# A change to a kernel

A Trainium2 kernel in Tile. Each change is traced through the code before it is run; then its result is given, and at the end why.

## The inputs

From the reference program:

~~~python
kernel_name = 'mk_decoder_postln_d1_seqx_r4_1c490b'
~~~

The reference program's inputs, by name, type and shape:

~~~text
x: float32 [16, 256, 512]
fside_S2_0: float32 [256]
ctx_2048: float32 [16, 256, 512]
L0_attn_w_norm: float32 [512]
L0_attn_W_in: float32 [2576, 512]
L0_attn_w_conv: float32 [1024, 1, 4]
L0_attn_dt_bias: float32 [16]
L0_attn_A_log: float32 [16]
L0_attn_W_h2i: float32 [1024, 16]
L0_attn_W_out: float32 [512, 1024]
L0_xattn_k: float32 [32, 512]
L0_ffn_W: float32 [512, 512]
L0_ffn_b: float32 [512]
L0_ffn_lora_A: float32 [8, 16, 512]
L0_ffn_lora_B: float32 [8, 512, 16]
L0_ffn_gate_w: float32 [8, 512]
L0_ffn_gate_b: float32 [8]
~~~

## The kernel

This version passes the check below.

~~~python
from contextlib import ExitStack
import concourse.bass as bass
import concourse.tile as tile
from concourse import mybir
from concourse.masks import make_identity
from concourse._compat import with_exitstack
F32 = mybir.dt.float32
AF = mybir.ActivationFunctionType
ALU = mybir.AluOpType
AX = mybir.AxisListType
PSUM = bass.MemoryType.PSUM
P = 128
B, S, D = 16, 256, 512
KD = D // P
NTOK = B * S
DI = 1024
NI = DI // P
H1, NST = 16, 16
HT = H1 * NST // P
HH = P // NST
RMS_EPS = 1.1920929e-07
LN_EPS = 1e-05
GT = 512
TT = GT // P
GB = GT // S
NH = 8
HX = S // NH
NL = D // P
NE, R = 8, 16
ER = NE * R
def layer_norm_stats(nc, pool, nhalf, src, tag):
    st = pool.tile([P, 6], F32, tag=f"st_{tag}", name=f"st_{tag}")
    nc.vector.bn_stats(st, src)
    mv = pool.tile([P, 2], F32, tag=f"mv_{tag}", name=f"mv_{tag}")
    nc.vector.bn_aggr(mv, st)
    ve = pool.tile([P, 1], F32, tag=f"ve_{tag}", name=f"ve_{tag}")
    nc.vector.tensor_scalar_add(ve, mv[:, 1:2], LN_EPS)
    rs = pool.tile([P, 1], F32, tag=f"rs_{tag}", name=f"rs_{tag}")
    nc.gpsimd.tensor_tensor(rs, ve, nhalf[:, 0:1], ALU.pow)
    return mv, rs
@with_exitstack
def decoder_kernel(
    ctx: ExitStack,
    tc: tile.TileContext,
    x,
    xT,
    ctxT,
    skip,
    toep,
    w_norm,
    Wxi,
    Wz,
    Wbc,
    WdtT,
    w_conv,
    dt_bias,
    A_log,
    Wh2iT,
    WoutT,
    WffnT,
    b_ffn,
    WglT,
    gate_b,
    loraB,
    out,
):
    nc = tc.nc
    const = ctx.enter_context(tc.tile_pool(name="const", bufs=1))
    ident = const.tile([P, P], F32, name="ident")
    make_identity(nc, ident)
    nhalf = const.tile([P, TT], F32, name="nhalf")
    nc.gpsimd.memset(nhalf, -0.5)
    ctx.enter_context(tc.manual_schedule())
    dram = ctx.enter_context(tc.tile_pool(name="dram", bufs=1, space=bass.MemoryType.DRAM))
    SH = S // P
    first = [dram.tile([B, P, D], F32, name=f"first{i}") for i in range(SH)]
    wp = ctx.enter_context(tc.tile_pool(name="w", bufs=1))
    big = ctx.enter_context(tc.tile_pool(name="big", bufs=2))
    q2 = ctx.enter_context(tc.tile_pool(name="q2", bufs=2))
    q3 = ctx.enter_context(tc.tile_pool(name="q3", bufs=3))
    ps_t = ctx.enter_context(tc.tile_pool(name="ps_t", bufs=2, space=PSUM))
    ps_s = ctx.enter_context(tc.tile_pool(name="ps_s", bufs=2, space=PSUM))
    def load_h(h):
        T = q2.tile([P, D], F32, tag="T", name="T")
        nc.sync.dma_start(T, toep[h])
        cT = q3.tile([P, NL, P], F32, tag="cT", name="cT")
        nc.sync.dma_start(cT, ctxT[h].rearrange("(c p) t -> p c t", p=P))
        return T, cT
    def load_v(h):
        vn = q3.tile([P, D], F32, tag="vn", name="vn", bufs=1)
        sh, hs = divmod(h, P // NH)
        nc.sync.dma_start(vn, first[sh][:, hs * NH : (hs + 1) * NH, :])
        return vn
    def turned_v(vn):
        tr = ps_t.tile([P, NL, P], F32, tag="tr", name="tr")
        for lc in range(NL):
            nc.tensor.transpose(tr[:, lc, :], vn[:, lc * P : (lc + 1) * P], ident)
        vT = q2.tile([P, NL, P], F32, tag="vT", name="vT")
        nc.scalar.copy(vT, tr)
        return vT
    def new_kv():
        return big.tile([P, NL, B, NH, NH], F32, tag="big", name="kv")
    def products(vT, cT, kv, mb):
        nc.vector.tensor_tensor(
            kv[:, mb],
            vT[:, mb].rearrange("p (b i) -> p b i", i=NH).unsqueeze(2)
            .to_broadcast([P, B, NH, NH]),
            cT[:, mb].rearrange("p (b j) -> p b j", j=NH).unsqueeze(3)
            .to_broadcast([P, B, NH, NH]),
            ALU.mult,
        )
    with ExitStack() as s1:
        w1 = s1.enter_context(tc.tile_pool(name="w1", bufs=1))
        xp = s1.enter_context(tc.tile_pool(name="x1", bufs=2 * TT))
        p1 = s1.enter_context(tc.tile_pool(name="p1", bufs=1))
        p2 = s1.enter_context(tc.tile_pool(name="p2", bufs=2))
        gp = s1.enter_context(tc.tile_pool(name="gp", bufs=NI))
        ps_mm = s1.enter_context(tc.tile_pool(name="ps_mm", bufs=4, space=PSUM))
        xg = x.rearrange("b (c p) d -> (b c) p d", p=P)
        xTg = xT.rearrange("(k p) n -> p k n", p=P)
        NG = NTOK // GT
        def load_x(g):
            xs = []
            for t in range(TT):
                xt = xp.tile([P, D], F32, tag="xt", name="xt")
                nc.sync.dma_start(xt, xg[g * TT + t])
                xs.append(xt)
            return xs
        xnT = p1.tile([P, KD, GT], F32, name="xnT")
        Xs = {
            "11": xnT[:, 0:2, 0:S],
            "12": xnT[:, 0:2, S:],
            "21": xnT[:, 2:4, 0:S],
            "22": xnT[:, 2:4, S:],
        }
        XT = p1.tile([P, 4, 2, S], F32, name="XT")
        for i in range(4):
            Xs[f"T{i + 1}"] = XT[:, i]
        def load_xT(g, queue):
            queue.dma_start(xnT, xTg[:, :, g * GT : (g + 1) * GT])
        A11, A12, A22, S3, S1, S2, S4 = range(7)
        def token_sums(eng):
            eng.tensor_tensor(Xs["T1"], Xs["12"], Xs["11"], ALU.subtract)
            eng.tensor_tensor(Xs["T2"], Xs["22"], Xs["T1"], ALU.subtract)
            eng.tensor_tensor(Xs["T3"], Xs["22"], Xs["12"], ALU.subtract)
            eng.tensor_tensor(Xs["T4"], Xs["21"], Xs["T2"], ALU.subtract)
        def weight_sums(eng, w, p):
            eng.tensor_tensor(w[:, p, S1], w[:, p, S3], w[:, p, A22], ALU.add)
            eng.tensor_tensor(w[:, p, S2], w[:, p, S1], w[:, p, A11], ALU.subtract)
            eng.tensor_tensor(w[:, p, S3], w[:, p, A11], w[:, p, S3], ALU.subtract)
            eng.tensor_tensor(w[:, p, S4], w[:, p, A12], w[:, p, S2], ALU.subtract)
        xs_next = load_x(0)
        wn = wp.tile([P, KD], F32, name="wn")
        nc.scalar.dma_start(wn, w_norm.rearrange("(k p) -> p k", p=P))
        load_xT(0, nc.scalar)
        w_xi = big.tile([P, NI // 2, 7, 2, P], F32, tag="big", name="w_xi")
        for p in range(NI // 2):
            nc.sync.dma_start(w_xi[:, p, 0:4], Wxi[:, p])
        wc = w1.tile([P, NI, 4], F32, name="wc")
        nc.scalar.dma_start(wc, w_conv.rearrange("(c p) o k -> p c (o k)", p=P))
        w_dt = w1.tile([P, KD, 2 * H1], F32, name="w_dt")
        nc.scalar.dma_start(w_dt, WdtT.rearrange("(k p) t -> p k t", p=P))
        dtb = w1.tile([P, H1], F32, name="dtb")
        nc.sync.dma_start(dtb, dt_bias.partition_broadcast(P))
        expA = w1.tile([P, H1], F32, name="expA")
        nc.sync.dma_start(expA, A_log.partition_broadcast(P))
        w_z = big.tile([P, NI // 2, 7, 2, P], F32, tag="big", name="w_z")
        for p in range(NI // 2):
            nc.sync.dma_start(w_z[:, p, 0:4], Wz[:, p])
        w_bc = w1.tile([P, 2, 7, 2, P], F32, name="w_bc")
        nc.sync.dma_start(w_bc[:, :, 0:4], Wbc)
        w_h = w1.tile([P, 2, P], F32, name="w_h")
        nc.gpsimd.memset(w_h, 0.0)
        for q in range(4):
            nc.sync.dma_start(
                w_h[32 * q : 32 * q + H1],
                Wh2iT.rearrange("h (cc q i) -> q h cc i", q=4, i=P)[q],
            )
        w_o = w1.tile([P, NI, D], F32, name="w_o")
        nc.sync.dma_start(w_o, WoutT.rearrange("(c p) d -> p c d", p=P))
        xis = [p1.tile([P, GB, S + 3], F32, name=f"xi{i}") for i in range(4)]
        for t in xis:
            nc.gpsimd.memset(t[:, :, 0:3], 0.0)
        mean = w1.tile([P, 2, NST], F32, name="mean")
        nc.gpsimd.memset(mean, 0.0)
        nc.gpsimd.memset(mean[0:64, 0, :], 1.0 / 64)
        nc.gpsimd.memset(mean[64:128, 1, :], 1.0 / 64)
        sel = w1.tile([P, HT, 4, 2 * H1], F32, name="sel")
        nc.gpsimd.memset(sel, 0.0)
        def bank():
            return ps_mm.tile([P, 512], F32, tag="mm", name="mm")
        def product(ps, w, p, a, b, start=False, stop=False, upon=False):
            for kc in range(2):
                nc.tensor.matmul(
                    ps,
                    w[:, p, a, kc, :],
                    Xs[b][:, kc, :],
                    start=start and kc == 0,
                    stop=stop and kc == 1,
                    skip_group_check=upon,
                )
        count = [0]
        def first_products(w, p):
            third = count[0] % 3 == 2
            count[0] += 1
            al, be = [
                ps_s.tile([P, 512], F32, tag="s", name="s") if third else bank() for _ in range(2)
            ]
            product(al[:, 0:S], w, p, A11, "11", start=True)
            product(al[:, S:], w, p, S2, "T2", stop=True)
            product(be[:, 0:S], w, p, S1, "T1", start=True)
            product(be[:, S:], w, p, S3, "T3", stop=True)
            return al, be
        def first_sums(al, be, to):
            u = p2.tile([P, S], F32, tag="u", name="u", bufs=3)
            nc.scalar.copy(u, al[:, 0:S])
            nc.vector.tensor_tensor(u, u, al[:, S:], ALU.add)
            nc.vector.tensor_tensor(to[3], u, be[:, S:], ALU.add)
            nc.vector.tensor_tensor(to[3], to[3], be[:, 0:S], ALU.add)
            return u
        def last_products(al, be, w, p):
            product(al[:, 0:S], w, p, A12, "21", upon=True)
            product(be[:, 0:S], w, p, S4, "22", upon=True)
            product(be[:, S:], w, p, A22, "T4", upon=True)
        def last_sums(al, be, u, to, func):
            nc.scalar.activation(to[0], al[:, 0:S], func)
            nc.vector.tensor_tensor(to[1], u, be[:, 0:S], ALU.add)
            nc.vector.tensor_tensor(to[2], u, be[:, S:], ALU.add)
        def rms(xs):
            ss = p2.tile([P, TT], F32, tag="ss", name="ss")
            for t in range(TT):
                sq = p2.tile([P, D], F32, tag="acc", name="sq", bufs=6)
                nc.scalar.activation(sq, xs[t], AF.Square, accum_out=ss[:, t : t + 1])
            ms = p2.tile([P, TT], F32, tag="ms", name="ms")
            nc.vector.tensor_scalar(ms, ss, 1.0 / D, RMS_EPS, ALU.mult, ALU.add)
            rstd = p2.tile([P, TT], F32, tag="rstd", name="rstd")
            nc.gpsimd.tensor_tensor(rstd, ms, nhalf, ALU.pow)
            return rstd
        def along_tokens(rstd):
            ps = ps_t.tile([P, GT], F32, tag="tr", name="rt")
            for t in range(TT):
                nc.tensor.matmul(
                    ps[:, t * P : (t + 1) * P],
                    rstd[:, t : t + 1].to_broadcast([P, P]),
                    ident,
                    start=True,
                    stop=True,
                )
            return ps
        def normed(rt):
            for kc in range(KD):
                nc.vector.scalar_tensor_tensor(
                    xnT[:, kc, :], xnT[:, kc, :], wn[:, kc : kc + 1], rt, ALU.mult, ALU.mult
                )
        bcs = [P, TT, H1]
        def dt_heads():
            d32 = ps_t.tile([P, P], F32, tag="tr", name="d32")
            for kc in range(KD):
                for q in range(TT):
                    nc.tensor.matmul(
                        d32[32 * q : 32 * (q + 1), :],
                        w_dt[:, kc, :],
                        xnT[:, kc, q * P : (q + 1) * P],
                        start=(kc == 0),
                        stop=(kc == KD - 1),
                    )
            dsb = p1.tile([P, P], F32, tag="dsb", name="dsb")
            nc.scalar.copy(dsb, d32)
            return dsb
        def widened(src, ht):
            wide = p2.tile([P, TT, HH, NST], F32, tag="wide", name="wide")
            nc.gpsimd.tensor_copy(
                wide,
                src[:, :, ht * HH : (ht + 1) * HH]
                .unsqueeze(3)
                .to_broadcast([P, TT, HH, NST]),
            )
            return wide
        def small(name):
            return p1.tile(bcs, F32, tag=name, name=name)
        def decays(dsb):
            dtok = ps_t.tile([P, TT, 2 * H1], F32, tag="tr", name="dtok")
            nc.tensor.transpose(dtok.rearrange("p t h -> p (t h)"), dsb, ident)
            dt, ab, e = small("dt"), small("ab"), small("e")
            nc.vector.tensor_tensor(
                dt, dtok[:, :, 0:H1], dtb.unsqueeze(1).to_broadcast(bcs), ALU.add
            )
            nc.vector.tensor_scalar(ab, dt, -1.0, None, ALU.mult)
            nc.vector.tensor_tensor(ab, ab, dt, ALU.max)
            nc.scalar.activation(e, ab, AF.Exp, scale=-1.0)
            yield
            u1, lg = small("u1"), small("lg")
            nc.vector.tensor_scalar_add(u1, e, 1.0)
            nc.scalar.activation(lg, u1, AF.Ln)
            yield
            same = small("same")
            nc.vector.tensor_scalar(same, u1, 1.0, None, ALU.is_equal)
            nc.vector.tensor_tensor(lg, lg, same, ALU.add)
            nc.vector.tensor_scalar_add(u1, u1, -1.0)
            nc.vector.tensor_tensor(u1, u1, same, ALU.add)
            nc.vector.reciprocal(u1, u1)
            nc.vector.tensor_tensor(lg, lg, u1, ALU.mult)
            nc.vector.tensor_tensor(lg, lg, e, ALU.mult)
            nc.vector.tensor_scalar(dt, dt, 0.0, None, ALU.max)
            nc.vector.tensor_tensor(dt, dt, lg, ALU.add)
            dA = small("dA")
            nc.vector.tensor_tensor(dA, dt, expA.unsqueeze(1).to_broadcast(bcs), ALU.mult)
            nc.scalar.activation(dA, dA, AF.Exp, scale=-1.0)
            dts[:] = [dt, dA]
            wides[:] = [widened(dt, 0), widened(dA, 0)]
            yield
        dts, wides = [], []
        def spread(wide):
            ps = ps_t.tile([P, GT], F32, tag="tr", name="bc")
            for t in range(TT):
                nc.tensor.transpose(
                    ps[:, t * P : (t + 1) * P],
                    wide[:, t].rearrange("p h n -> p (h n)"),
                    ident,
                )
            return ps
        for ht in range(HT):
            for q in range(4):
                nc.vector.tensor_reduce(
                    sel[:, ht, q, ht * HH : (ht + 1) * HH],
                    ident.rearrange("p (h n) -> p h n", n=NST),
                    AX.X,
                    ALU.add,
                )
        weight_sums(nc.vector, w_xi, 0)
        weight_sums(nc.vector, w_xi, 1)
        normed(along_tokens(rms(xs_next)))
        token_sums(nc.vector)
        weight_sums(nc.vector, w_xi, 2)
        weight_sums(nc.vector, w_xi, 3)
        nc.scalar.activation(expA, expA, AF.Exp)
        for p in range(NI // 2):
            weight_sums(nc.gpsimd, w_z, p)
        for p in range(2):
            weight_sums(nc.gpsimd, w_bc, p)
        heads = {}
        for g in range(NG):
            xs = xs_next
            more = g + 1 < NG
            if more:
                xs_next = load_x(g + 1)
            else:
                loaded = [load_h(0), load_h(1)]
            accs, zs, silus = [], [], []
            def places(kind, p):
                if kind == "x":
                    two = [t[:, :, 3:] for t in (xis[2 * p % 4], xis[2 * p % 4 + 1])]
                    return [t[:, b, :] for t in two for b in range(GB)]
                if kind == "z":
                    two = [gp.tile([P, GT], F32, tag="zs", name="zs") for _ in range(2)]
                    zs.extend(two)
                else:
                    two = [p2.tile([P, GT], F32, tag=kind, name=kind) for _ in range(2)]
                    (Bs if kind == "b" else Cs).extend(two)
                return [t[:, b * S : (b + 1) * S] for t in two for b in range(GB)]
            Bs, Cs = [], []
            def mixed(c):
                xi = xis[c % 4]
                acc = p2.tile([P, GB, S], F32, tag="acc", name="acc", bufs=6)
                nc.vector.tensor_scalar(acc, xi[:, :, 3:], wc[:, c, 3:4], None, ALU.mult)
                for k in range(2, -1, -1):
                    nc.vector.scalar_tensor_tensor(
                        acc, xi[:, :, k : k + S], wc[:, c, k : k + 1], acc, ALU.mult, ALU.add
                    )
                accs.append(acc)
                silus.append(acc)
            def head_means(ht):
                xm = ps_t.tile([P, GT], F32, tag="tr", name="xm")
                for q in range(4):
                    nc.tensor.matmul(
                        xm[32 * q : 32 * (q + 1), :],
                        mean.rearrange("p h n -> p (h n)"),
                        accs[4 * ht + q].rearrange("p b s -> p (b s)"),
                        start=True,
                        stop=True,
                    )
                m = p2.tile([P, GT], F32, tag="acc", name="m", bufs=6)
                nc.scalar.copy(m, xm)
                return m
            def states(ht, m, dtS, dAS):
                nc.vector.tensor_tensor(m, m, dtS, ALU.mult)
                nc.vector.tensor_tensor(Bs[ht], Bs[ht], m, ALU.mult)
                for b in range(GB):
                    one = Bs[ht][:, b * S : (b + 1) * S]
                    nc.vector.tensor_tensor_scan(
                        one, dAS[:, b * S : (b + 1) * S], one, 0.0, ALU.mult, ALU.add
                    )
            def outputs(ht):
                nc.vector.tensor_tensor(Bs[ht], Bs[ht], Cs[ht], ALU.mult)
            kinds = {"x": w_xi, "z": w_z, "b": w_bc, "c": w_bc}
            order = [("x", 0), ("z", 0), ("x", 1), ("x", 2), ("z", 1), ("x", 3)]
            if g == 0:
                order = [("x", 0), ("x", 1), ("z", 0), ("x", 2), ("z", 1), ("x", 3)]
            order += [("b", 0), ("c", 1), ("z", 2), ("z", 3)]
            before = None
            def finish_products():
                kind, p, al, be, u, to = before
                last_products(al, be, kinds[kind], p)
            def finish_sums():
                kind, p, al, be, u, to = before
                last_sums(al, be, u, to, AF.Silu if kind == "z" else AF.Copy)
                ready, silus[:] = silus[:], []
                for acc in ready:
                    nc.scalar.activation(acc, acc, AF.Silu)
                if kind == "x":
                    mixed(2 * p)
                    mixed(2 * p + 1)
                if kind == "z":
                    nc.scalar.activation(to[1], to[1], AF.Silu)
                    nc.scalar.activation(zs[2 * p + 1], zs[2 * p + 1], AF.Silu)
            for i, (kind, p) in enumerate(order):
                if i == 6:
                    ms = [head_means(0)]
                if i == 7:
                    spreads = [spread(w) for w in wides]
                    wides = [widened(d, 1) for d in dts]
                al, be = first_products(kinds[kind], p)
                if i == 8:
                    ms.append(head_means(1))
                    dtS = spread(wides[0])
                if i == 9:
                    yps = ps_t.tile([P, GT], F32, tag="tr", name="yps")
                    for ht in range(HT):
                        nc.tensor.matmul(
                            yps,
                            sel[:, ht].rearrange("p q h -> p (q h)"),
                            Bs[ht],
                            start=(ht == 0),
                            stop=(ht == HT - 1),
                        )
                if before is not None:
                    finish_products()
                if i == 8:
                    dAS = spread(wides[1])
                to = places(kind, p)
                u = first_sums(al, be, to)
                if before is not None:
                    finish_sums()
                if i == 7:
                    states(0, ms[0], *spreads)
                if i == 8:
                    outputs(0)
                    states(1, ms[1], dtS, dAS)
                    outputs(1)
                    if more:
                        rstd = rms(xs_next)
                if i == 9:
                    yT = p2.tile([P, GT], F32, tag="wide", name="yT")
                    nc.scalar.copy(yT, yps)
                before = (kind, p, al, be, u, to)
                if g == 0:
                    if i == 1:
                        parts = decays(dt_heads())
                    if 1 <= i <= 3:
                        next(parts)
            def spread_heads(cc):
                pss = []
                for q in range(4):
                    ps = bank()
                    nc.tensor.matmul(
                        ps,
                        w_h[32 * q : 32 * (q + 1), cc, :],
                        yT[32 * q : 32 * (q + 1), :],
                        start=True,
                        stop=True,
                    )
                    pss.append(ps)
                return pss
            def gated(cc, pss):
                for q in range(4):
                    z = zs[4 * cc + q]
                    nc.vector.tensor_tensor(z, z, pss[q], ALU.mult)
            finish_products()
            pss = spread_heads(0)
            finish_sums()
            gated(0, pss)
            gated(1, spread_heads(1))
            if more:
                load_xT(g + 1, nc.sync)
                rt = along_tokens(rstd)
            for n, t in enumerate(range(TT) if more else (0, 2, 1, 3)):
                ps = bank()
                for c in range(NI):
                    nc.tensor.matmul(
                        ps,
                        zs[c][:, t * P : (t + 1) * P],
                        w_o[:, c, :],
                        start=(c == 0),
                        stop=(c == NI - 1),
                    )
                    if not more and n == 3 and c == 3:
                        heads["vT"] = turned_v(heads["vn"].pop(0))
                        heads["vn"] = [load_v(1)]
                if not more and n == 3:
                    heads["kv"] = new_kv()
                    for mb in range(NL):
                        products(heads["vT"], loaded[0][1], heads["kv"], mb)
                if more and n == 1:
                    parts = decays(dt_heads())
                r = xs[t]
                nc.vector.scalar_tensor_tensor(r, r, 2.0, ps, ALU.mult, ALU.add)
                mv, rs = layer_norm_stats(nc, p2, nhalf, r, "a")
                nc.vector.tensor_scalar(r, r, mv[:, 0:1], rs, ALU.subtract, ALU.mult)
                bi, sh = divmod(g * TT + t, SH)
                nc.sync.dma_start(first[sh][bi], r)
                if more and n == 0:
                    normed(rt)
                    token_sums(nc.gpsimd)
                if more and n > 0:
                    next(parts)
                if not more and n == 1:
                    heads["vn"] = [load_v(0)]
                if g == 0 and n == 0:
                    skip_bc = wp.tile([P, S], F32, name="skip_bc")
                    nc.sync.dma_start(skip_bc, skip.partition_broadcast(P))
                    w_gl = wp.tile([P, KD, NE + ER], F32, name="w_gl")
                    nc.sync.dma_start(w_gl, WglT.rearrange("(k p) e -> p k e", p=P))
                    w_f = wp.tile([P, KD, D], F32, name="w_f")
                    nc.sync.dma_start(w_f, WffnT.rearrange("(k p) o -> p k o", p=P))
                    w_lb = wp.tile([ER, D], F32, name="w_lb")
                    nc.sync.dma_start(w_lb, loraB)
                    b_bc = wp.tile([P, D], F32, name="b_bc")
                    nc.sync.dma_start(b_bc, b_ffn.partition_broadcast(P))
                    gb_bc = wp.tile([P, NE], F32, name="gb_bc")
                    nc.sync.dma_start(gb_bc, gate_b.partition_broadcast(P))
                    tri = wp.tile([P, NE, NE], F32, name="tri")
                    nc.gpsimd.memset(tri, 0.0)
                    for e in range(1, NE):
                        nc.gpsimd.memset(tri[:, e, 0:e], 1.0)
                    share = wp.tile([P, P], F32, name="share")
                    nc.gpsimd.memset(share, 1.0 / D)
            if g == 1:
                for kc in range(KD):
                    own = w_f[:, kc, kc * P : (kc + 1) * P]
                    nc.vector.tensor_tensor(own, own, ident, ALU.add)
                for w, cols in ((w_f, D), (w_gl, NE + ER)):
                    ps = bank()
                    for kc in range(KD):
                        nc.tensor.matmul(
                            ps[:, 0:cols],
                            share,
                            w[:, kc, :],
                            start=(kc == 0),
                            stop=(kc == KD - 1),
                        )
                    for kc in range(KD):
                        nc.vector.tensor_tensor(
                            w[:, kc, :], w[:, kc, :], ps[:, 0:cols], ALU.subtract
                        )
    with ExitStack() as s2:
        p2 = s2.enter_context(tc.tile_pool(name="r2", bufs=2, reuse_waits="tile"))
        ps_y = s2.enter_context(
            tc.tile_pool(name="ps_y", bufs=2, space=PSUM, reuse_waits="tile")
        )
        full = [P, NL * B, NH]
        def skip_sums(h, vT, cT):
            cf = cT.rearrange("p c (b i) -> p (c b) i", i=NH)
            vf = vT.rearrange("p c (b i) -> p (c b) i", i=NH)
            sk = p2.tile(full, F32, tag="sk", name="sk")
            nc.gpsimd.tensor_tensor(
                sk,
                cf,
                skip_bc[:, h * NH : (h + 1) * NH].unsqueeze(1).to_broadcast(full),
                ALU.mult,
            )
            nc.gpsimd.tensor_tensor(sk, sk, vf, ALU.mult)
            ws = p2.tile([P, NL * B], F32, tag="ws", name="ws")
            nc.vector.tensor_reduce(ws, sk, AX.X, ALU.add)
            return ws
        def skip_and_residual(vT, cT, ws):
            cf = cT.rearrange("p c (b i) -> p (c b) i", i=NH)
            vf = vT.rearrange("p c (b i) -> p (c b) i", i=NH)
            o = p2.tile([P, NL, P], F32, tag="o", name="o")
            of = o.rearrange("p c (b i) -> p (c b) i", i=NH)
            nc.gpsimd.tensor_tensor(of, cf, ws.unsqueeze(2).to_broadcast(full), ALU.mult)
            nc.gpsimd.tensor_tensor(of, of, vf, ALU.add)
            return o
        def convolve(T, kv, lb):
            kvf = kv.rearrange("p c b j i -> p c (b j i)")
            y = ps_y.tile([P, 2, 512], F32, tag="y", name="y")
            for half in range(2):
                for mb in range(lb + 1):
                    nc.tensor.matmul(
                        y[:, half, :],
                        T[:, (lb - mb) * P : (lb - mb + 1) * P],
                        kvf[:, mb, half * 512 : (half + 1) * 512],
                        start=(mb == 0),
                        stop=(mb == lb),
                    )
            return y
        def contract(y, cT, red, lb):
            pr = p2.tile([P, P, NH], F32, tag="pr", name="pr")
            nc.vector.tensor_tensor(
                pr.rearrange("p (b j) i -> p b j i", j=NH),
                y.rearrange("p a (b j i) -> p (a b) j i", j=NH, i=NH),
                cT[:, lb].rearrange("p (b i) -> p b i", i=NH).unsqueeze(2)
                .to_broadcast([P, B, NH, NH]),
                ALU.mult,
            )
            nc.vector.tensor_reduce(red[:, lb], pr, AX.X, ALU.add)
        def centred_squares(src, total, tag):
            nm = p2.tile([P, 1], F32, tag=f"nm_{tag}", name=f"nm_{tag}")
            nc.gpsimd.tensor_scalar(nm, total, -1.0 / D, None, ALU.mult)
            sq = p2.tile([P, D], F32, tag="sq", name="sq")
            var = p2.tile([P, 1], F32, tag=f"var_{tag}", name=f"var_{tag}")
            nc.scalar.activation(sq, src, AF.Square, bias=nm, accum_out=var)
            rs = p2.tile([P, 1], F32, tag=f"rs_{tag}", name=f"rs_{tag}")
            nc.gpsimd.tensor_scalar(var, var, 1.0 / D, LN_EPS, ALU.mult, ALU.add)
            nc.gpsimd.tensor_tensor(rs, var, nhalf[:, 0:1], ALU.pow)
            return nm, rs
        def transposed(src):
            tr = ps_t.tile([P, KD, P], F32, tag="tr", name="tr")
            for kc in range(KD):
                nc.tensor.transpose(tr[:, kc, :], src[kc], ident)
            return tr
        def gates(gl, rs):
            lg = p2.tile([P, NE], F32, tag="lg", name="lg")
            nc.vector.scalar_tensor_tensor(lg, gl[:, 0:NE], rs, gb_bc, ALU.mult, ALU.add)
            nm = p2.tile([P, 1], F32, tag="nm", name="nm")
            nc.vector.tensor_reduce(nm, lg, AX.X, ALU.max, negate=True)
            ex = p2.tile([P, NE], F32, tag="ex", name="ex")
            nc.scalar.activation(ex, lg, AF.Exp, bias=nm)
            sq = [P, NE, NE]
            own = lg.unsqueeze(2).to_broadcast(sq)
            other = lg.unsqueeze(1).to_broadcast(sq)
            cmp = p2.tile([P, NE, 2, NE], F32, tag="cmp", name="cmp")
            nc.vector.tensor_tensor(cmp[:, :, 1, :], other, own, ALU.is_equal)
            nc.vector.tensor_tensor(cmp[:, :, 0, :], other, own, ALU.is_gt)
            nc.vector.tensor_tensor(cmp[:, :, 1, :], cmp[:, :, 1, :], tri, ALU.mult)
            rank = p2.tile([P, NE], F32, tag="rank", name="rank")
            nc.vector.tensor_reduce(rank, cmp, AX.XY, ALU.add)
            den = p2.tile([P, 1], F32, tag="den", name="den")
            nc.vector.scalar_tensor_tensor(
                ex, rank, 1.5, ex, ALU.is_lt, ALU.mult, accum_out=den
            )
            nc.vector.reciprocal(den, den)
            xa = p2.tile([P, NE, R], F32, tag="xa", name="xa")
            nc.vector.scalar_tensor_tensor(
                xa,
                gl[:, NE:].rearrange("p (e r) -> p e r", r=R),
                den,
                ex.unsqueeze(2).to_broadcast([P, NE, R]),
                ALU.mult,
                ALU.mult,
            )
            return xa
        def finish(h, base, rs):
            x3 = p2.tile([P, D], F32, tag="x3", name="x3")
            total = p2.tile([P, 1], F32, tag="sum_c", name="sum_c")
            nc.vector.scalar_tensor_tensor(
                x3, base, rs, b_bc, ALU.mult, ALU.add, accum_out=total
            )
            nm, rs = centred_squares(x3, total, "c")
            nb = p2.tile([P, 1], F32, tag="nb", name="nb")
            nc.gpsimd.tensor_tensor(nb, nm, rs, ALU.mult)
            res = p2.tile([P, D], F32, tag="res", name="res")
            nc.scalar.activation(res, x3, AF.Identity, bias=nb, scale=rs)
            nc.sync.dma_start(out[h * P : (h + 1) * P, :], res)
        vT_next, kv_next, vns = heads["vT"], heads["kv"], heads["vn"]
        ws_next = skip_sums(0, vT_next, loaded[0][1])
        last = None
        for h in range(HX + 1):
            on, nxt, ff = h < HX, h + 1 < HX, last is not None
            if on:
                (T, cT), vT, kv, ws = loaded[0], vT_next, kv_next, ws_next
                loaded = loaded[1:]
                if h + 2 < HX:
                    loaded.append(load_h(h + 2))
                red = p2.tile([P, NL, P], F32, tag="red", name="red")
                if nxt:
                    vT_next = turned_v(vns.pop(0))
                    if h + 2 < HX:
                        vns.append(load_v(h + 2))
                y = convolve(T, kv, 3)
            if ff:
                o_f, red_f, y0_f, cT_f = last
                contract(y0_f, cT_f, red_f, 0)
                nc.vector.tensor_tensor(o_f, o_f, red_f, ALU.add)
            if on:
                o = skip_and_residual(vT, cT, ws)
                if nxt:
                    cT_n = loaded[0][1]
                    kv_next = new_kv()
                    products(vT_next, cT_n, kv_next, 0)
                    products(vT_next, cT_n, kv_next, 1)
                contract(y, cT, red, 3)
            if ff:
                tr = transposed([o_f[:, lc, :] for lc in range(NL)])
                src = tr.rearrange("p c l -> p (c l)")
                sq = p2.tile([P, D], F32, tag="sq", name="sq")
                total = p2.tile([P, 1], F32, tag="sum_b", name="sum_b")
                nc.scalar.activation(sq, src, AF.Identity, accum_out=total)
                _, rs = centred_squares(src, total, "b")
                gl = ps_s.tile([P, NE + ER], F32, tag="s", name="gl")
                for kc in range(KD):
                    nc.tensor.matmul(
                        gl, o_f[:, kc, :], w_gl[:, kc, :], start=(kc == 0), stop=(kc == KD - 1)
                    )
            if on:
                y = convolve(T, kv, 2)
                if nxt:
                    products(vT_next, cT_n, kv_next, 2)
            if ff:
                xa = gates(gl, rs)
                base = ps_s.tile([P, D], F32, tag="s", name="base")
                for kc in range(KD):
                    nc.tensor.matmul(
                        base, o_f[:, kc, :], w_f[:, kc, :], start=(kc == 0), stop=False
                    )
            if on:
                contract(y, cT, red, 2)
                y = convolve(T, kv, 1)
            if nxt:
                products(vT_next, cT_n, kv_next, 3)
                ws_next = skip_sums(h + 1, vT_next, cT_n)
            if ff:
                xat = ps_s.tile([ER, P], F32, tag="s", name="xat")
                nc.tensor.transpose(xat, xa.rearrange("p e r -> p (e r)"), ident)
                xaT = p2.tile([ER, P], F32, tag="xaT", name="xaT")
                nc.scalar.copy(xaT, xat)
            if on:
                contract(y, cT, red, 1)
                y = convolve(T, kv, 0)
            if ff:
                nc.tensor.matmul(base, xaT, w_lb, start=False, stop=True)
                finish(h - 1, base, rs)
            last = (o, red, y, cT) if on else None
def kernel(**inputs):
    import numpy as np
    import concourse.bacc as bacc
    from concourse.bass_utils import run_bass_kernel_spmd
    a = {n: np.asarray(v) for n, v in inputs.items()}
    k = a["L0_xattn_k"]
    kpad = np.zeros((HX, P + D), k.dtype)
    kpad[:, P:] = k
    rows = np.arange(D)[None, :] - np.arange(P)[:, None]
    toep = kpad[:, np.where(rows < 0, 0, rows + P)]
    W_in = a["L0_attn_W_in"]
    def pairs(w):
        w = w.reshape(-1, 2, P, 2, 2, P).transpose(5, 0, 1, 3, 4, 2)
        return np.stack([w[:, :, 0, 0], w[:, :, 0, 1], w[:, :, 1, 1], w[:, :, 1, 0]], axis=2)
    lora_A = a["L0_ffn_lora_A"].reshape(ER, D)
    given = {
        "x": a["x"],
        "xT": a["x"].reshape(NTOK, D).T,
        "ctxT": a["ctx_2048"].reshape(B, HX, NH, D).transpose(1, 3, 0, 2).reshape(HX, D, P),
        "skip": a["fside_S2_0"],
        "toep": toep,
        "w_norm": a["L0_attn_w_norm"],
        "Wxi": pairs(W_in[DI : 2 * DI]),
        "Wz": pairs(W_in[0:DI]),
        "Wbc": pairs(W_in[2 * DI + H1 :]),
        "WdtT": W_in[2 * DI : 2 * DI + 2 * H1].T,
        "w_conv": a["L0_attn_w_conv"],
        "dt_bias": a["L0_attn_dt_bias"],
        "A_log": a["L0_attn_A_log"],
        "Wh2iT": a["L0_attn_W_h2i"].T,
        "WoutT": a["L0_attn_W_out"].T,
        "WffnT": a["L0_ffn_W"].T,
        "b_ffn": a["L0_ffn_b"],
        "WglT": np.concatenate([a["L0_ffn_gate_w"], lora_A], axis=0).T,
        "gate_b": a["L0_ffn_gate_b"],
        "loraB": a["L0_ffn_lora_B"].transpose(0, 2, 1).reshape(ER, D),
    }
    nc = bacc.Bacc("TRN2", target_bir_lowering=False, num_devices=1)
    arrays, args = {}, []
    for name, v in given.items():
        v = np.ascontiguousarray(v)
        arrays[f"in_{name}"] = v
        args.append(
            nc.dram_tensor(f"in_{name}", v.shape, mybir.dt.from_np(v.dtype), kind="ExternalInput").ap()
        )
    args.append(nc.dram_tensor("out_0", (NTOK, D), F32, kind="ExternalOutput").ap())
    with tile.TileContext(nc) as tc:
        decoder_kernel(tc, *args)
    r = run_bass_kernel_spmd(nc, [arrays], core_ids=[0])
    got = r.results[0]["out_0"].reshape(HX, B, NH, D)
    return np.ascontiguousarray(got.transpose(1, 0, 2, 3)).reshape(B, S, D)
~~~

## The check

Each version is built for the chip and then run in the instruction-level simulator with its race detector on. The run must end, and the outputs must be finite and agree with the reference within bounds. A version can fail by a data race, a semaphore race, a deadlock, NaN or inf, wrong values, a read of memory that it has not written, or a refusal by the build. The simulator fills memory that was never written with NaN and refuses most reads of bytes that still belong to an earlier tile. Tile gives a tile its slot at its first write; tiles of one tag take their slots in the order in which the code first writes them, while other ready work may be reordered; a deadlock over slots is found when the kernel is built.

## Change 1, to the kernel above

~~~diff
--- before.py
+++ after.py
@@ -80,12 +80,14 @@
     q3 = ctx.enter_context(tc.tile_pool(name="q3", bufs=3))
     ps_t = ctx.enter_context(tc.tile_pool(name="ps_t", bufs=2, space=PSUM))
     ps_s = ctx.enter_context(tc.tile_pool(name="ps_s", bufs=2, space=PSUM))
-    def load_h(h):
+    def load_T(h):
         T = q2.tile([P, D], F32, tag="T", name="T")
         nc.sync.dma_start(T, toep[h])
+        return T
+    def load_c(h):
         cT = q3.tile([P, NL, P], F32, tag="cT", name="cT")
         nc.sync.dma_start(cT, ctxT[h].rearrange("(c p) t -> p c t", p=P))
-        return T, cT
+        return cT
     def load_v(h):
         vn = q3.tile([P, D], F32, tag="vn", name="vn", bufs=1)
         sh, hs = divmod(h, P // NH)
@@ -199,10 +201,7 @@
                     stop=stop and kc == 1,
                     skip_group_check=upon,
                 )
-        count = [0]
-        def first_products(w, p):
-            third = count[0] % 3 == 2
-            count[0] += 1
+        def first_products(w, p, third):
             al, be = [
                 ps_s.tile([P, 512], F32, tag="s", name="s") if third else bank() for _ in range(2)
             ]
@@ -327,12 +326,11 @@
                     AX.X,
                     ALU.add,
                 )
-        weight_sums(nc.vector, w_xi, 0)
-        weight_sums(nc.vector, w_xi, 1)
         normed(along_tokens(rms(xs_next)))
+        weight_sums(nc.gpsimd, w_xi, 0)
         token_sums(nc.vector)
-        weight_sums(nc.vector, w_xi, 2)
-        weight_sums(nc.vector, w_xi, 3)
+        for p in range(1, NI // 2):
+            weight_sums(nc.vector, w_xi, p)
         nc.scalar.activation(expA, expA, AF.Exp)
         for p in range(NI // 2):
             weight_sums(nc.gpsimd, w_z, p)
@@ -345,7 +343,7 @@
             if more:
                 xs_next = load_x(g + 1)
             else:
-                loaded = [load_h(0), load_h(1)]
+                Ts, cTs = [load_T(0), load_T(1)], [load_c(0), load_c(1)]
             accs, zs, silus = [], [], []
             def places(kind, p):
                 if kind == "x":
@@ -419,7 +417,7 @@
                 if i == 7:
                     spreads = [spread(w) for w in wides]
                     wides = [widened(d, 1) for d in dts]
-                al, be = first_products(kinds[kind], p)
+                al, be = first_products(kinds[kind], p, i % 3 == 0)
                 if i == 8:
                     ms.append(head_means(1))
                     dtS = spread(wides[0])
@@ -475,14 +473,13 @@
                 for q in range(4):
                     z = zs[4 * cc + q]
                     nc.vector.tensor_tensor(z, z, pss[q], ALU.mult)
+            pss = spread_heads(0)
             finish_products()
-            pss = spread_heads(0)
             finish_sums()
             gated(0, pss)
             gated(1, spread_heads(1))
             if more:
                 load_xT(g + 1, nc.sync)
-                rt = along_tokens(rstd)
             for n, t in enumerate(range(TT) if more else (0, 2, 1, 3)):
                 ps = bank()
                 for c in range(NI):
@@ -499,7 +496,7 @@
                 if not more and n == 3:
                     heads["kv"] = new_kv()
                     for mb in range(NL):
-                        products(heads["vT"], loaded[0][1], heads["kv"], mb)
+                        products(heads["vT"], cTs[0], heads["kv"], mb)
                 if more and n == 1:
                     parts = decays(dt_heads())
                 r = xs[t]
@@ -509,7 +506,7 @@
                 bi, sh = divmod(g * TT + t, SH)
                 nc.sync.dma_start(first[sh][bi], r)
                 if more and n == 0:
-                    normed(rt)
+                    normed(along_tokens(rstd))
                     token_sums(nc.gpsimd)
                 if more and n > 0:
                     next(parts)
@@ -662,20 +659,18 @@
             nc.scalar.activation(res, x3, AF.Identity, bias=nb, scale=rs)
             nc.sync.dma_start(out[h * P : (h + 1) * P, :], res)
         vT_next, kv_next, vns = heads["vT"], heads["kv"], heads["vn"]
-        ws_next = skip_sums(0, vT_next, loaded[0][1])
+        ws_next = skip_sums(0, vT_next, cTs[0])
         last = None
         for h in range(HX + 1):
             on, nxt, ff = h < HX, h + 1 < HX, last is not None
             if on:
-                (T, cT), vT, kv, ws = loaded[0], vT_next, kv_next, ws_next
-                loaded = loaded[1:]
-                if h + 2 < HX:
-                    loaded.append(load_h(h + 2))
+                T, cT, vT, kv, ws = Ts.pop(0), cTs.pop(0), vT_next, kv_next, ws_next
                 red = p2.tile([P, NL, P], F32, tag="red", name="red")
                 if nxt:
                     vT_next = turned_v(vns.pop(0))
                     if h + 2 < HX:
                         vns.append(load_v(h + 2))
+                        cTs.append(load_c(h + 2))
                 y = convolve(T, kv, 3)
             if ff:
                 o_f, red_f, y0_f, cT_f = last
@@ -684,7 +679,7 @@
             if on:
                 o = skip_and_residual(vT, cT, ws)
                 if nxt:
-                    cT_n = loaded[0][1]
+                    cT_n = cTs[0]
                     kv_next = new_kv()
                     products(vT_next, cT_n, kv_next, 0)
                     products(vT_next, cT_n, kv_next, 1)
@@ -726,6 +721,8 @@
             if on:
                 contract(y, cT, red, 1)
                 y = convolve(T, kv, 0)
+                if h + 2 < HX:
+                    Ts.append(load_T(h + 2))
             if ff:
                 nc.tensor.matmul(base, xaT, w_lb, start=False, stop=True)
                 finish(h - 1, base, rs)
~~~

### Trace

1. The diff, hunk by hunk.
 - `load_h` becomes `load_T` (q2, tag `T`, 2 slots) and `load_c` (q3, tag `cT`, 3 slots).
 - `first_products` takes `third` as an argument and the counter is removed. This decides between `ps_s` tag `s` (2 banks) and `ps_mm` tag `mm` (4 banks).
 - `weight_sums` for `w_xi` pair 0 moves to gpsimd after `normed`; pairs 1 to 3 run on vector after `token_sums`.
 - The last group fills `Ts` and `cTs`.
 - The call passes `i % 3 == 0`.
 - `spread_heads(0)` moves ahead of `finish_products()`, taking four `mm` banks.
 - `along_tokens(rstd)` moves from before the output loop to inside `n == 0` (`ps_t`, tag `tr`).
 - `products`, `skip_sums` and `cT_n` read `cTs[0]`.
 - In the head loop, `load_c(h + 2)` comes after `load_v(h + 2)`, and `load_T(h + 2)` after `convolve(T, kv, 0)`.

2. Names. Does any use of `loaded`, `load_h` or `count` survive? Uses of `loaded` were the last-group fill, `products` at n == 3, `skip_sums(0, ...)`, the unpacking at the top of the head loop with `loaded = loaded[1:]` and `loaded.append(load_h(h + 2))` below it, and `cT_n`. All of them are rewritten. `count` was read only in `first_products`. No stale name remains.

3. List indices, HX = 32. Before h = 0, `Ts` = [T0, T1] and `cTs` = [c0, c1].
 - h = 0: pops T0 and c0; appends c2, giving `cTs` = [c1, c2]. `cT_n` = c1, which is head h+1. At the end T2 is appended, `Ts` = [T1, T2].
 - h = 15: pops T15 and c15; `cT_n` = c16; appends c17 and T17.
 - h = 30: pops T30 and c30; h + 2 = 32 appends nothing; `cT_n` = c31.
 - h = 31: pops T31 and c31, both lists end empty; `nxt` is false, so `cTs[0]` is not read.
 - h = 32: `on` is false, nothing is popped.
 The append of c sits under `if nxt`, and h + 2 < 32 implies `nxt`, so no load is skipped. Heads and buffers match.

4. Slots of `T`. T(h+2) takes the slot of T(h). Its DMA is now written after `y = convolve(T, kv, 0)`, the last read of T(h). The sync queue then waits on the tensor engine's convolutions of head h. Do those convolutions wait on anything behind that load on sync? Later on sync come `out[...]` in `finish(h - 1)`, `load_v(h + 3)` and `load_c(h + 3)`. The convolutions of head h need T(h), loaded two iterations earlier, and kv(h), built in the previous iteration. Nothing behind the load is needed, so no cycle forms here.

5. Slots of `cT`. Three slots; c(h+2) reuses that of c(h-1). The last read of c(h-1) is `contract(y0_f, cT_f, red_f, 0)`, written after `load_c(h + 2)` in iteration h. Can that hang? The contract needs y0 of head h-1, from the previous iteration's convolve, and red_f. Neither depends on a sync DMA behind this one. Before it on sync is now `load_v(h + 2)`, whose single `vn` slot frees when `turned_v` of head h+1 has transposed it; those transposes are written just above. Their `tr` slot depends on earlier iterations. Sync therefore stalls only until vector reaches the contract, and vector does not wait for sync there. c(h+2) is first read in iteration h+1. This closes as well.

6. Banks under `i % 3 == 0`. `s` takes i = 0, 3, 6, 9; `mm` takes i = 1, 2, 4, 5, 7, 8. A pair opened at i is completed at i+1 by `finish_products` and `finish_sums`.
 - i = 1 and 2 fill four `mm` banks.
 - i = 3 takes `s`, whose i = 0 pair was finished at i = 1.
 - i = 4 takes the pair of i = 1, finished at i = 2; the pair of i = 2 was finished at i = 3.
 - i = 7 takes the pair of i = 4, finished at i = 5; i = 8 takes the pair of i = 5, finished at i = 6.
 - i = 9 takes `s`, the pair of i = 6, finished at i = 7.
 - The next group's i = 0 also takes `s`, right after i = 9. Does this collide? The pair of i = 9 is finished by the calls after the loop, before the next group starts. Both slots are released by earlier instructions.
 No reuse waits on a later read in the same engine's stream.

7. Written-bits. The Trainium skill's PSUM page says `first_mm` clears a whole bank's bits over the written quadrants. `al` and `be` are each [P, 512] fp32, exactly 2 KiB. In each, the start=True product on columns 0:S comes first and the S: product follows without start, so it overwrites cleared bits; `upon` products add later to set bits. Moving the pair between pools changes no bank sharing, and between opening and finishing nothing else is written to that bank.

8. `spread_heads(0)` before `finish_products()`. Four `mm` banks are needed while the i = 9 pair is open. That pair is in `s`. The last four `mm` tiles are those of i = 7 and i = 8; the second pair is finished in `finish_sums` at i = 9, written earlier. Operands: `yT` is copied by scalar at i = 9 from `yps`, also earlier. So the tensor engine stalls only on work already queued. With the pair in `mm`, two banks would have stayed open and this order would have hung; `i % 3 == 0` puts i = 9 in `s`, as 9 % 3 = 0.
 Then `gated(0, pss)` reads zs[0..3], from z pairs 0 and 1, finished long before; `spread_heads(1)` reuses banks after `gated(0)` reads them. `finish_sums` between does not need an `mm` bank. Closed.

9. The move of `along_tokens`. At n = 0 the tensor engine does eight matmuls into an `mm` bank, then four into `tr`. `rstd` was written by `rms(xs_next)` at i = 8. The `tr` sequence is yps, rt, then d32 and dtok from n = 1 on. rt takes a slot two back, dAS, read by `states(1, ...)` at i = 8. d32 takes that of yps, copied at i = 9; dtok takes rt's, read by `normed` written at n = 0. `normed` precedes `token_sums` and `dt_heads` in the text, and xnT is loaded before. In the last group `more` is false and neither move applies.

10. The weight sums. For pair 0 on gpsimd, operands are SBUF fp32 slices, legal for that engine; `w_z` is treated by the same calls. S1 feeds S2, S2 feeds S4, and S3 is overwritten after S1 has read it; each lane stays in its partition, and Tile records the dependencies. `rms` puts its pow on gpsimd before these sums, so `normed` is not held behind them. The first read is `first_products(w_xi, 0)` at i = 0, later in the text. Pairs `range(1, 4)` cover 1, 2, 3, each summed once. Each formula and operand is unchanged, so values hold.

11. Weighing. Space is unchanged, as no tile or pool grew. The riskiest new access is the four-bank grab by `spread_heads(0)` while a product pair is open; it closes because `i % 3 == 0` places that pair in `ps_s`. The next riskiest, `load_c(h + 2)` waiting on a later contract, has no return dependency. The forecast is that the version passes.

Verdict before the run: it passes the check (chance of passing: 91 in 100).

### Result

The version passed the check.

## Why change 1 passed

A near version deadlocked:

~~~text
DeadlockException: Deadlock detected!
Tile mm_661 (needed by I-662, InstMatmult from kernel.py::466) is waiting for a slot of tag 'mm' (without tag= or offset=, a tile's tag is its name) of pool 'ps_mm' (bufs=4); all of that tag's slots are held by mm_624, mm_625, mm_657, mm_659.
If the tiles on a line above must be live at the same time, raise bufs= for their tag or give some of them another tag.
  line 779, in kernel: with tile.TileContext(nc) as tc:
~~~

From that version to this one:

~~~diff
--- before.py
+++ after.py
@@ -202,8 +202,5 @@
                     skip_group_check=upon,
                 )
-        count = [0]
-        def first_products(w, p):
-            third = count[0] % 3 == 2
-            count[0] += 1
+        def first_products(w, p, third):
             al, be = [
                 ps_s.tile([P, 512], F32, tag="s", name="s") if third else bank() for _ in range(2)
@@ -421,5 +418,5 @@
                     spreads = [spread(w) for w in wides]
                     wides = [widened(d, 1) for d in dts]
-                al, be = first_products(kinds[kind], p)
+                al, be = first_products(kinds[kind], p, i % 3 == 0)
                 if i == 8:
                     ms.append(head_means(1))
~~~

The tight place is `pss = spread_heads(0)` standing before `finish_products()`. It first-writes four `mm` tiles, and `ps_mm` has `bufs=4`, while the pair opened at i = 9 still awaits `finish_products()` and `finish_sums()`. The new call `first_products(kinds[kind], p, i % 3 == 0)` puts that pair on `ps_s` tag `s`, since 9 % 3 = 0, so all four `mm` slots can become free.

The near version keeps the counter, `count[0] % 3 == 2`. A group makes ten calls, so the last call of the first group has count 9, and 9 % 3 = 0 is not 2: that pair takes `mm`. The message then fits: an InstMatmult needs `mm_661` while the four slots are held by `mm_624`, `mm_625`, `mm_657` and `mm_659`. Likely the first two are the open pair `al`, `be` and the other two are `spread_heads` banks; the message gives no variable names. The third `spread_heads` matmul waits for a slot whose release needs `last_products` and `last_sums`, written after it, while the two `spread_heads` banks are released only by `gated(0, pss)`, later still.

The deciding rule comes from the message, the stated slot order and the kernel's `tc.manual_schedule()`: tiles of one tag are first written in code order, a slot stays held until its last reader, and under `tc.manual_schedule()` each engine issues its instructions in the order written, so `last_products` cannot pass the waiting matmul.

On a chip. No chip run of this version is shown, and a pass in the simulator leaves that open.

The trace in hindsight. The forecast was right, and step 8 decided it: it named the four-bank grab, put the i = 9 pair in `s`, and predicted the hang the near version shows. Step 6's recount holds: `s` at i = 0, 3, 6, 9.

Step 9 says "rt takes a slot two back, dAS". The `tr` order at the end is dtS, dAS at i = 8, then yps at i = 9, then rt, so dAS is indeed two back; that count stands. Its "rt, then d32 and dtok" also recounts correctly. 

The pass settles the doubts in steps 4 and 5 about sync-queue stalls for this build; the near version isolates only the bank choice.

To carry over. When a change moves a block that first-writes all slots of a PSUM tag ahead of the code that finishes an open pair, check which tag that open pair holds at that exact iteration, counting calls across groups if a running counter picks the pool.
